# A change to a kernel

A Trainium2 kernel in raw Bass. Each change is traced through the code before it is run; then its result is given, and at the end why.

## The inputs

From the reference program:

~~~python
kernel_name = 'mk_gnn_preln_d2_gnn_r8_c03c21'
~~~

The reference program's inputs, by name, type and shape:

~~~text
x: float32 [50000, 16]
src: int32 [850000]
dst: int32 [850000]
edge_attr_3: float32 [850000, 3]
edge_attr_48: float32 [850000, 48]
edge_type_6: int32 [850000]
L0_gnn_W: float32 [5, 8, 8]
L0_gnn_Bv: float32 [5, 8]
L1_gnn_fc0_w1: float32 [48, 48]
L1_gnn_fc0_b1: float32 [48]
L1_gnn_fc0_w2: float32 [48, 320]
L1_gnn_fc0_b2: float32 [320]
L1_gnn_fc1_w1: float32 [48, 48]
L1_gnn_fc1_b1: float32 [48]
L1_gnn_fc1_w2: float32 [48, 320]
L1_gnn_fc1_b2: float32 [320]
L1_gnn_bn0_gs: float32 [16]
L1_gnn_bn0_bs: float32 [16]
L1_gnn_bn0_gv: float32 [4]
L1_gnn_bn1_gs: float32 [16]
L1_gnn_bn1_bs: float32 [16]
~~~

## The kernel

This version passes the check below. Parts that the changes do not touch are left out, as marked.

~~~python
from contextlib import ExitStack
import numpy as np
import concourse.bass as bass
from concourse import mybir
F32 = mybir.dt.float32
I32 = mybir.dt.int32
U16 = mybir.dt.uint16
BF16 = mybir.dt.bfloat16
ALU = mybir.AluOpType
ACT = mybir.ActivationFunctionType
AX = mybir.AxisListType.X
RMAX = bass.bass_isa.ReduceOp.max
P = 128
TPG = 8
GPT = 4
EPG = P * TPG
REPL = 4
EPS = 1e-5
NS, NV, SH = 16, 4, 3
H = 48
WN = NS * NS + NS * NV
NT = 5
L0 = 8 * NS
ROW_A = 32
ROW_B = NS
COLS_A = 34
COLS_B = NS + 1
LIVE = (COLS_A - 2, COLS_B - 1)
TAB = NV * SH + NS
PIECES = 16
ZW = 1280
def build(nc, N, NG, x, src_cols, dst_cols, typ_cols, vec_cols, src_row, dst_row, attr, turn_no,
          ident, code, spare, columns, node_mask, copy_mask, w_l0, b_l0, w1, b1, w2a, w2b,
          gs0, bs0, gv0, gs1, bs1, out):
    K = x.shape[1] // NS
    NP = P * K
    N0 = N // 8
    K0 = K // 8
    NP0 = P * K0
    TT = NG * TPG
    TURNS = NG // GPT
    PG = NG // PIECES
    XW = K * NS
    def dram(name, shape, dt=F32):
        return nc.dram_tensor(name, shape, dt, kind="Internal").ap()
    z_tab = dram("z_tab", (NP0 * NT, L0))
    z_idx = dram("z_idx", (P, TT), I32)
    side0 = dram("side0", (P, NG * 2 * TPG))
    side = dram("side", (P, NG * 4 * TPG))
    src16 = dram("src16", (NG * EPG,), U16)
    rel16 = dram("rel16", (NG * EPG,), BF16)
    first_d = dram("first_d", (NG,), I32)
    wide_d = dram("wide_d", (NG,), I32)
    h_tab = dram("h_tab", (NP, NS))
    s_tab = dram("s_tab", (NP, TAB))
    h_parts = dram("h_parts", (NP, 3 * NS), BF16)
    s_parts = dram("s_parts", (NP, 3 * TAB), BF16)
    acc0 = [dram(f"acc0_{r}", (NP0 + P, L0)) for r in range(REPL)]
    accA = [dram(f"accA_{r}", (NP + P, ROW_A)) for r in range(REPL)]
    accB = [dram(f"accB_{r}", (NP + P, ROW_B)) for r in range(REPL)]
    with ExitStack() as ctx:
        def sb(name, shape, dt=F32):
            return ctx.enter_context(nc.sbuf_tensor(name, shape, dt))
        def sem(name):
            return ctx.enter_context(nc.semaphore(name))
        xs = sb("xs", [P, XW])
        T = sb("T", [P, K * TAB])
        rcount = sb("rcount", [P, K])
        mask = sb("mask", [P, K])
# ... lines 70 to 74 left out
        cmask = sb("cmask", [P, NS])
        wl = sb("wl", [P, NT * 8])
        bl = sb("bl", [P, NT * 8])
        Mk = sb("Mk", [P, NT * L0])
        w1_sb = [sb(f"w1_{r}", [P, P]) for r in range(2)]
        b1_sb = [sb(f"b1_{r}", [P, 1]) for r in range(2)]
        w2_sb = [sb(f"w2_{r}", [P, 2 * WN]) for r in range(2)]
        bn = sb("bn", [P, 5 * NS])
        stat = sb("stat", [P, 8, 32])
        vmax = sb("vmax", [P, 2])
        last_turn_sb = sb("last_turn_sb", [P, 1], I32)
        first_sb = sb("first_sb", [1, NG], I32)
        wide_sb = sb("wide_sb", [1, NG + 2 * GPT], I32)
        any_wide = sb("any_wide", [1, 1], I32)
        wide_turn = sb("wide_turn", [1, TURNS + 1], I32)
        zero = sb("zero", [P, ZW])
        ARENA = max(20480, K * TAB * 5 // 2, 4 * XW)
        arena = sb("arena", [P, ARENA])
        def carve(sizes):
            views, at = [], 0
            for n in sizes:
                views.append(arena[:, at:at + n])
                at += n
            assert at <= ARENA, at
            return views
        banks = [ctx.enter_context(nc.psum_tensor(f"bank{i}", [P, 512], F32)) for i in range(4)]
        wide = [ctx.enter_context(nc.psum_tensor(f"wide{i}", [P, 2, 512], F32)) for i in range(2)]
# ... lines 102 to 110 left out
        def k16(t):
            return t.rearrange("p (k c) -> p k c", c=NS)
        def per_node(v, w):
            return v.unsqueeze(2).broadcast_to([P, K, w])
        def per_chan(v, w):
            return v.unsqueeze(1).broadcast_to([P, K, w])
        def link(ins):
            chain[0] += 1
            ins.then_inc(c, 1)
            nc.vector.wait_ge(c, chain[0])
        def dve_sqrt(ap):
            nsq[0] += 1
            nc.vector.sem_inc(sqrt_in, 1)
            nc.vector.wait_ge(sqrt_out, nsq[0])
        def wait_past(eng, sem_, count):
            if not isinstance(count, int) or count > 0:
                eng.wait_ge(sem_, count)
        ZEACH = (K0 - 1) // PIECES
        ZFIRST = K0 - PIECES * ZEACH
        x_in = sem("x_in")
        h0_done = sem("h0_done")
        zT_done, zTc_done, z_mm, z_sum, z_out = (sem(s) for s in ("zT_done", "zTc_done", "z_mm", "z_sum", "z_out"))
        pc_in, pc_out = ([sem(f"{w}{u}") for u in range(2)] for w in ("pc_in", "pc_out"))
        pc_done = sem("pc_done")
        pc_sq, pc_root = sem("pc_sq"), sem("pc_root")
        psem, qsem = sem("pc_step"), sem("pc_tail")
        bound_in, bound_red, bound_out = sem("bound_in"), sem("bound_red"), sem("bound_out")
        l0_done = sem("l0_done")
        wide_idx, wide_rows, wide_in, wide_max, row_in = (
            sem(s) for s in ("wide_idx", "wide_rows", "wide_in", "wide_max", "row_in"))
        paced, zh_done = sem("paced"), sem("zh_done")
        y_in, y_used = sem("y_in"), sem("y_used")
        h1_done, h1_out = sem("h1_done"), sem("h1_out")
        rA_done, rB_done = sem("rA_done"), sem("rB_done")
# ... lines 145 to 149 left out
        ZMEM = XW + 2 * P + 2 * NT * L0
        d_p, _, h_p, zTs, zh, zts, bias_row = carve([XW, ARENA - XW - ZMEM, XW, P, P, NT * L0, NT * L0])
        bias_row = bias_row[0:1, :]
        W8 = PG * TPG
# ... lines 154 to 159 left out
            def __init__(b, views):
                b.src, b.dst, b.typ, b.vec, b.side, b.side0, b.zi, b.turn, b.srow, b.drow, b.src16, b.rel16, b.stat = views
                b.src, b.dst, b.typ, b.zi = (t.bitcast(I32) for t in (b.src, b.dst, b.typ, b.zi))
                b.srow, b.drow = b.srow.bitcast(I32), b.drow.bitcast(I32)
                b.src16, b.rel16 = b.src16.bitcast(U16), b.rel16.bitcast(BF16)
                b.first, b.wide = b.stat[:, 4:5].bitcast(I32), b.stat[:, 5:6].bitcast(I32)
        n = len(through)
        pieces = [Piece(v[4:4 + n]), Piece(v[4 + n:])]
# ... lines 168 to 173 left out
        zi = v[4].bitcast(I32).rearrange("p (s t) -> p s t", s=GPT)
# ... lines 175 to 180 left out
        PT = 3 * TPG
# ... lines 182 to 191 left out
        G = v[7].bitcast(BF16).rearrange("p (s e) -> p s e", s=2)
# ... lines 193 to 204 left out
        TP = 4
        KP = K // TP
# ... lines 207 to 245 left out
                r.vec = sem(name + "_vec")
                r.squared = sem(name + "_squared")
                r.msgs = sem(name + "_msgs")
        R0, RA, RB = EdgeLoop("l0", 0), EdgeLoop("a", 1), EdgeLoop("b", 2)
        @block.sync
        def _(sp):
            sp.dma_start(xs[:, :], x).then_inc(x_in, 16)
            n = 0
            for dst_, src_ in ((ident_sb[:, :], ident), (code_sb[:, :], code), (spare0[:, :], spare),
                               (mask[:, :], node_mask), (cmask[:, :], copy_mask), (wl[:, :], w_l0),
                               (bl[:, :], b_l0.partition_broadcast(P)), (w1_sb[0][:, :], w1[0]),
                               (w1_sb[1][:, :], w1[1]), (b1_sb[0][:, :], b1[0]), (b1_sb[1][:, :], b1[1]),
                               (w2_sb[0][:, :], w2a), (w2_sb[1][:, :], w2b),
                               (bn[:, 0:NS], gs0.partition_broadcast(P)), (bn[:, NS:2 * NS], bs0.partition_broadcast(P)),
                               (bn[:, 2 * NS:3 * NS], gs1.partition_broadcast(P)),
                               (bn[:, 3 * NS:4 * NS], bs1.partition_broadcast(P)),
                               (bn[:, 4 * NS:4 * NS + NV], gv0.partition_broadcast(P))):
                sp.dma_start(dst_, src_).then_inc(ld_const, 16)
                n += 1
            assert n == NCONST
            sp.wait_ge(h0_done, 1)
            src_rows = src_row.rearrange("(g e) -> g e", e=EPG)
            dst_rows = dst_row.rearrange("(g e) -> g e", e=EPG)
            def load(q, u):
                b = pieces[u]
                wait_past(sp, pc_done, q - 1)
                sp.dma_start(b.src, src_cols[:, bass.ds(q * W8, W8)]).then_inc(pc_in[u], 16)
                sp.dma_start(b.dst, dst_cols[:, bass.ds(q * W8, W8)]).then_inc(pc_in[u], 16)
                sp.dma_start(b.typ, typ_cols[:, bass.ds(q * W8, W8)]).then_inc(pc_in[u], 16)
                sp.dma_start(b.vec, vec_cols[:, bass.ds(q * 3 * W8, 3 * W8)]).then_inc(pc_in[u], 16)
                sp.dma_start(b.turn, turn_no[:, bass.ds(q * PG, PG)]).then_inc(pc_in[u], 16)
                sp.dma_start(b.srow[0:PG, :], src_rows[bass.ds(q * PG, PG), :]).then_inc(pc_in[u], 16)
                sp.dma_start(b.drow[0:PG, :], dst_rows[bass.ds(q * PG, PG), :]).then_inc(pc_in[u], 16)
            def store(q, u):
                b = pieces[u]
                sp.wait_ge(pc_done, q + 1)
                sp.dma_start(side[:, bass.ds(q * 4 * W8, 4 * W8)], b.side).then_inc(pc_out[u], 16)
                sp.dma_start(side0[:, bass.ds(q * 2 * W8, 2 * W8)], b.side0).then_inc(pc_out[u], 16)
                sp.dma_start(z_idx[:, bass.ds(q * W8, W8)], b.zi).then_inc(pc_out[u], 16)
                sp.dma_start(src16.rearrange("(g e) -> g e", e=EPG)[bass.ds(q * PG, PG), :], b.src16[0:PG, :]).then_inc(pc_out[u], 16)
                sp.dma_start(rel16.rearrange("(g e) -> g e", e=EPG)[bass.ds(q * PG, PG), :], b.rel16[0:PG, :]).then_inc(pc_out[u], 16)
                sp.dma_start(first_d.unsqueeze(1)[bass.ds(q * PG, PG), :], b.first[0:PG, :]).then_inc(pc_out[u], 16)
                sp.dma_start(wide_d.unsqueeze(1)[bass.ds(q * PG, PG), :], b.wide[0:PG, :]).then_inc(pc_out[u], 16)
            def load_store(q, last):
                load(q + 1, 1)
                store(q, 0)
                if not last:
                    load(q + 2, 0)
                store(q + 1, 1)
            load(0, 0)
            load_store(0, False)
            with sp.Fori(1, PIECES // 2 - 1) as h:
                load_store(h * 2, False)
            load_store(PIECES - 2, True)
            for u in range(2):
                sp.wait_ge(pc_out[u], 112 * (PIECES // 2))
            sp.dma_start(first_sb[:, :], first_d.unsqueeze(0)).then_inc(row_in, 16)
            sp.dma_start(wide_sb[:, 0:NG], wide_d.unsqueeze(0)).then_inc(wide_in, 16)
            sp.dma_start(first_i, first_d.partition_broadcast(P)).then_inc(wide_in, 16)
            sp.dma_start(columns_sb, columns).then_inc(wide_in, 16)
            sp.wait_ge(bound_out, 1)
            turns = sp.value_load(last_turn_sb[0:1, 0:1], min_val=2, max_val=TURNS - 1) + 1
            def inputs0(it, wide):
                for s in range(GPT):
                    g = it * GPT + s
                    sp.wait_ge(R0.inputs_free, g + 1)
                    sp.dma_start(zi[:, s, :], z_idx[:, bass.ds(g * TPG, TPG)]).then_inc(R0.ld_idx[s], 16)
                    sp.dma_start(sd0[:, s, :], side0[:, bass.ds(g * 2 * TPG, 2 * TPG)]).then_inc(R0.ld_rest[s], 16)
                    if wide:
                        sp.dma_start(rowb0[:, s, :], dst_row[bass.ds(g * EPG, EPG)].partition_broadcast(P)).then_inc(R0.ld_rest[s], 16)
            sp.wait_ge(R0.set_up, 1)
            with sp.If(sp.value_load(any_wide[0:1, 0:1], min_val=0, max_val=1) > 0):
                with sp.Fori(0, turns) as it:
                    inputs0(it, True)
            with sp.Else():
                with sp.Fori(0, turns) as it:
                    inputs0(it, False)
            sp.wait_ge(l0_done, 1)
            for r in range(REPL):
                sp.dma_start(y_st[r], acc0[r][0:NP0, :].rearrange("(p k) c -> p (k c)", p=P)).then_inc(y_in, 16)
            sp.wait_ge(h1_done, 1)
            sp.dma_start(h_tab.rearrange("(p k) c -> p (k c)", p=P), nb[0]).then_inc(h1_out, 16)
# ... lines 328 to 331 left out
            HE = EPG // 2
            def feed(R, tab, width):
                with sp.Fori(0, TURNS) as it:
                    for s in range(GPT):
# ... lines 336 to 339 left out
                        for j in range(2):
                            sp.dma_start(ea[64 * j:64 * j + H, s, :], attr[:, bass.ds(g * EPG + j * HE, HE)]).then_inc(R.ld_rest[s], 16)
                        sp.dma_start(srow16[:, s, :], src16[bass.ds(g * EPG, EPG)].partition_broadcast(P)).then_inc(R.ld_rest[s], 16)
                        sp.dma_start(drow16[:, s, :], rel16[bass.ds(g * EPG, EPG)].partition_broadcast(P)).then_inc(R.ld_rest[s], 16)
                        sp.dma_start(sd[:, s, :], side[:, bass.ds(g * 4 * TPG, 4 * TPG)]).then_inc(R.ld_rest[s], 16)
                        sp.dma_start(window[:, s, 0:3 * width], tab[bass.ds(first, P), :]).then_inc(R.ld_rest[s], 16)
            def tables(R, acc, st, row, n):
                for q in range(TP):
                    if q:
                        sp.wait_ge(t_used[n], q)
                    for r in range(REPL):
                        sp.dma_start(st[r], acc[r][0:NP, :].rearrange("(p k) c -> p (k c)", p=P)
                                     [:, q * KP * row:(q + 1) * KP * row]).then_inc(t_in[n], 16)
# ... lines 353 to 359 left out
            sp.wait_ge(s_out, 32)
            feed(RB, s_parts, TAB)
            sp.wait_ge(rB_done, 1)
            tables(RB, accB, stB, ROW_B, 1)
            sp.wait_ge(fin, 1)
            sp.dma_start(out, xs[:, :]).then_inc(fin_out, 16)
            sp.wait_ge(fin_out, 16)
        @block.gpsimd
        def _(pool):
            last_row = {rows: pool.to_reg(rows - 1) for rows in sorted({NP0 * NT, NP, NP0 + P, NP + P})}
            def gather(dst_, tab, idx, signal):
                pool.indirect_dma_start(out=dst_, out_offset=None, in_=tab,
                                        in_offset=bass.IndirectOffsetOnAxis(ap=idx, axis=0),
                                        bounds_check=last_row[tab.shape[0]], oob_is_err=True).then_inc(signal, 16)
            def add_rows(tab, src_, idx, signal):
                pool.indirect_dma_start(out=tab, out_offset=bass.IndirectOffsetOnAxis(ap=idx, axis=0),
                                        in_=src_, in_offset=None, bounds_check=last_row[tab.shape[0]],
                                        oob_is_err=True, compute_op=ALU.add).then_inc(signal, 16)
            pool.wait_ge(zero_set, 1)
            n = 0
            for acc in acc0 + accA + accB:
                flat = acc.rearrange("(p k) c -> p (k c)", p=P)
                w = flat.shape[1]
                for a in range(0, w, ZW):
                    b = min(w, a + ZW)
                    pool.dma_start(flat[:, a:b], zero[:, 0:b - a]).then_inc(zeroed, 16)
                    n += 1
            pool.wait_ge(zeroed, 16 * n)
            pool.wait_ge(bound_in, 1)
            pool.partition_all_reduce(vmax[:, 1:2], vmax[:, 0:1], P, RMAX).then_inc(bound_red, 1)
            pool.wait_ge(bound_red, 1)
            pool.tensor_copy(last_turn_sb[:, :], vmax[:, 1:2]).then_inc(bound_out, 1)
            pool.wait_ge(bound_out, 1)
            last_turn = pool.value_load(last_turn_sb[0:1, 0:1], min_val=2, max_val=TURNS - 1)
            R = R0
            pool.wait_ge(z_out, 16 * K0)
            def scatter(R, g, s, acc, rows, idx, between):
                pool.wait_ge(R.out_ready, g + 1)
                pool.wait_ge(R.idx_ready, g + 1)
                for t in range(TPG):
                    wait_past(pool, R.summed[t % REPL], 16 * (TPG // REPL) * g + 16 * (t // REPL))
                    pool.sem_inc(paced, 1)
                    add_rows(acc[t % REPL], rows[:, s, t, :], idx[:, s, t:t + 1], R.summed[t % REPL])
                    between(t)
                pool.sem_inc(R.out_free, 1)
            def fetch0_waits(g, s, turn):
                pool.wait_ge(R.ld_idx[s], 16 * turn + 16)
                pool.wait_ge(R.x_free, g + 1)
                pool.sem_inc(paced, 1)
            def fetch0(s, t):
                gather(zb[:, s, t, 0:L0], z_tab, zi[:, s, t:t + 1], R.gathered[s])
            def body0(it, last):
                for s in range(GPT):
                    g = it * GPT + s
                    ahead = (s + 2) % GPT
                    more = not (last and s + 2 >= GPT)
                    if more:
                        fetch0_waits(g + 2, ahead, it + (s + 2) // GPT)
                    scatter(R, g, s, acc0, out0, ui0, lambda t: fetch0(ahead, t) if more else None)
# ... lines 419 to 459 left out
            def edges(R, tab, width, acc, row, xcols):
                rows = outflat.rearrange("p (s t c) -> p s t c", s=GPT, t=TPG)[:, :, :, 0:row]
                def hand_over(g, s, wide):
                    pool.wait_ge(R.x_copied, g + 1)
                    pool.sem_inc(paced, 1)
                    with pool.If(wide > 0):
                        pool.reg_add(fetched, fetched, 1)
                        n = pool.snap(fetched, min_val=1, max_val=2 * NG)
                        pool.dma_start(di, dst_cols[:, bass.ds(g * TPG, TPG)]).then_inc(wide_idx, 16)
                        pool.wait_ge(wide_idx, 16 * n)
                        pool.sem_inc(paced, 1)
# ... lines 471 to 475 left out
                def body(it, last):
                    wide = pool.value_load(wide_turn[0:1, bass.ds(it + 1, 1)], min_val=0, max_val=1)
                    for s in range(GPT):
                        g = it * GPT + s
                        if not (last and s + 3 >= GPT):
                            hand_over(g + 3, (s + 3) % GPT, wide)
                        scatter(R, g, s, acc, rows, ui, lambda t: None)
# ... lines 483 to 502 left out
        def _(pe):
            pe.wait_ge(h0_done, 1)
            pe.wait_ge(ld_const, 16 * NCONST)
            half = NT * L0 // 2
            def z_tile(k):
                wait_past(pe, zTc_done, k)
                pe.wait_ge(zh_done, k + 1)
                pe.transpose(banks[0][:, 0:P], zh, ident_sb[:, :]).then_inc(zT_done, 1)
                pe.wait_ge(zTc_done, k + 1)
                wait_past(pe, z_sum, 2 * k)
                for i in range(2):
                    pe.matmul(banks[1 + i][:, 0:half], zTs, Mk[:, i * half:(i + 1) * half], start=True, stop=False)
                    pe.matmul(banks[1 + i][:, 0:half], ones[0:1, :], bias_row[:, i * half:(i + 1) * half],
                              start=False, stop=True).then_inc(z_mm, 1)
            z_tile(0)
            with pe.Fori(1, K0) as k:
# ... lines 519 to 521 left out
            R = R0
            def join0(it):
                for s in range(GPT):
                    g = it * GPT + s
                    pe.wait_ge(R.gathered[s], 16 * TPG * it + 16 * TPG)
                    pe.wait_ge(R.S_built, g + 1)
                    wait_past(pe, R.idx_ready, g)
                    for t in range(TPG):
                        last = pe.matmul(banks[t // 3][:, (t % 3) * (L0 + 1):(t % 3 + 1) * (L0 + 1)],
                                         S0[:, s % 2, t * P:(t + 1) * P], zb[:, s, t, :], start=True, stop=True)
                    last.then_inc(R.joined, 1)
            def sum0_window(it):
                for s in range(GPT):
                    g = it * GPT + s
                    pe.wait_ge(R.gathered[s], 16 * TPG * it + 16 * TPG)
                    pe.wait_ge(R.S_built, g + 1)
                    wait_past(pe, R.out_ready, g - 1)
                    for t in range(TPG):
                        last = pe.matmul(banks[s % 2][:, 0:L0], S0[:, s % 2, t * P:(t + 1) * P], zb[:, s, t, 0:L0],
                                         start=(t == 0), stop=(t == TPG - 1))
                    last.then_inc(R.joined, 1)
# ... lines 543 to 551 left out
            def edges(R, cols, width):
                r = R.n - 1
                live = LIVE[r]
                Mp = Mparts[:, 0:3 * TPG * cols].rearrange("p (q t c) -> p q t c", q=3, t=TPG)
                def hidden(g, s, turn):
                    pe.wait_ge(R.ld_rest[s], R.rest * turn + R.rest)
                    wait_past(pe, R.relu, g)
                    pe.matmul(banks[0][:, :], w1_sb[r][:, :], ea[:, s, :],
                              start=True, stop=True).then_inc(R.hid, 1)
                def pick(g, s):
                    pe.wait_ge(R.G_built, g + 1)
                    wait_past(pe, R.x_copied, g)
                    for t in range(TPG):
                        for q in range(3):
                            last = pe.matmul(banks[1][:, t * width:(t + 1) * width], G[:, s % 2, t * P:(t + 1) * P],
                                             window[:, s, q * width:(q + 1) * width], start=(q == 0), stop=(q == 2))
                    last.then_inc(R.picked, 1)
                def weights(g, s, k, first=False):
                    pe.wait_ge(R.relu, g + 1)
                    if not (first and k < 2):
                        pe.wait_ge(R.prod, 4 * g + k - 1)
                    for j in range(2):
                        last = pe.matmul(wide[k % 2][:, j, 0:WN], hT[:, s % 2, k * P:(k + 1) * P],
                                         w2_sb[r][:, j * WN:(j + 1) * WN], start=True, stop=True)
                    last.then_inc(R.weights, 1)
                def join(g, s):
                    pe.wait_ge(R.parted, g + 1)
                    pe.wait_ge(R.S_built, g + 1)
                    wait_past(pe, R.idx_ready, g - 1)
                    for t in range(TPG):
                        for q in range(3):
                            w = cols if q == 0 else live
                            last = pe.matmul(banks[2 + s % 2][:, t * cols:t * cols + w], Sm[:, s % 2, t * P:(t + 1) * P],
                                             Mp[:, q, t, 0:w], start=(q == 0), stop=(q == 2))
                    last.then_inc(R.joined, 1)
# ... lines 587 to 609 left out
            def totals():
                for i in range(2):
                    totals.n += 1
                    pe.wait_ge(part_in, totals.n)
                    pe.matmul(banks[0][:, 0:32], ones[:, :], stat[:, 0, :], start=True, stop=True).then_inc(part_sum, 1)
            totals.n = 0
            edges(RA, COLS_A, NS)
# ... lines 617 to 620 left out
        def _(act):
            def root(ap, bias_done, signal_done):
                act.wait_ge(sqrt_in, bias_done)
                act.activation(ap, ap, ACT.Sqrt).then_inc(signal_done, 1)
            root(small[:, 1, :], 1, sqrt_out)
            act.wait_ge(h0_done, 1)
            def z_copies(k):
                wait_past(act, zT_done, k)
                act.copy(zh, h_p[:, bass.ds(k * P, P)]).then_inc(zh_done, 1)
                act.wait_ge(zT_done, k + 1)
                wait_past(act, z_mm, 2 * k)
                act.copy(zTs, banks[0][:, 0:P]).then_inc(zTc_done, 1)
            z_rows = z_tab.rearrange("(p k t) c -> p k (t c)", p=P, t=NT)
            half = NT * L0 // 2
            def z_leave(k):
                wait_past(act, z_out, 16 * k)
                for i in range(2):
                    act.wait_ge(z_mm, 2 * k + i + 1)
                    act.copy(zts[:, i * half:(i + 1) * half], banks[1 + i][:, 0:half]).then_inc(z_sum, 1)
                act.wait_ge(z_sum, 2 * k + 2)
                act.dma_start(z_rows[:, bass.ds(k, 1), :].rearrange("p a c -> p (a c)"), zts).then_inc(z_out, 16)
            for k in range(ZFIRST):
                z_copies(k)
# ... lines 644 to 652 left out
            R = R0
# ... lines 654 to 674 left out
            def edges(R, cols, row, width, xcols):
# ... lines 676 to 679 left out
                M = Mflat[:, 0:2 * TPG * cols].rearrange("p (s t c) -> p s t c", s=2, t=TPG)
                def relu(g, s, first=False):
                    act.wait_ge(R.hid, g + 1)
                    if not first:
                        act.wait_ge(R.weights, 4 * g - 4)
                    act.activation(hT[:, s % 2, :], banks[0][:, :], ACT.Relu, bias=b1_sb[r][:, :]).then_inc(R.relu, 1)
                def part(g, s, q):
                    if q == 0:
                        act.wait_ge(R.msgs, g + 1)
                        wait_past(act, R.joined, g)
                    else:
                        act.wait_ge(R.rest_left, g + 1)
                    w = cols if q == 0 else live
                    act.copy(Mp[:, q, :, 0:w], M[:, s % 2, :, 0:w]).then_inc(R.cast, 1)
                def distances(g, s, turn, t0):
                    act.wait_ge(R.ld_rest[s], R.rest * turn + R.rest)
                    wait_past(act, R.S_built, g)
                    for t in range(t0, t0 + 4):
                        last = act.activation(dist[:, t * P:(t + 1) * P], srow16[:, s, t * P:(t + 1) * P], ACT.Square,
                                              scale=-1.0, bias=sd[:, s, 24 + t:25 + t])
                    last.then_inc(R.squared, 1)
                def build_S(g, s):
                    act.wait_ge(R.squared, 2 * g + 2)
                    act.sem_inc(R.rows_free, 1)
                    wait_past(act, R.joined, g - 1)
                    act.activation(Sm[:, s % 2, :], dist, ACT.Relu, scale=-2.0, bias=ones[:, 0:1]).then_inc(R.S_built, 1)
                def copy_rows(g, s):
                    act.wait_ge(R.picked, g + 1)
                    act.wait_ge(R.x_free, g + 1)
                    act.copy(xg[:, s, :, xcols:xcols + width],
                             banks[1][:, 0:TPG * width].rearrange("p (t c) -> p t c", c=width)).then_inc(R.x_copied, 1)
                def copy_out(g, s):
                    act.wait_ge(R.joined, g + 1)
                    act.wait_ge(R.out_free, g + 1)
                    ps = banks[2 + s % 2][:, 0:TPG * cols].rearrange("p (t c) -> p t c", c=cols)
                    last = act.copy(outv[:, s, :, 0:NS], ps[:, :, 0:NS])
                    if row == ROW_A:
                        last = act.copy(outv[:, s, :, NS:NS + 13], ps[:, :, 20:33])
                    last.then_inc(R.out_ready, 1)
# ... lines 719 to 753 left out
        def _(dve):
            tt, ts, red = dve.tensor_tensor, dve.tensor_scalar, dve.tensor_reduce
            def norm_relu(src_, dst_, tmp):
                m, rs = small[:, 0, :], small[:, 1, :]
                link(red(m, k16(src_), AX, ALU.add))
                link(ts(m, m, 1.0 / NS, None, ALU.mult))
                link(tt(k16(dst_), k16(src_), per_node(m, NS), ALU.subtract))
                link(tt(tmp, dst_, dst_, ALU.mult))
                link(red(rs, k16(tmp), AX, ALU.add))
                link(ts(rs, rs, 1.0 / NS, EPS, ALU.mult, ALU.add))
                dve_sqrt(rs)
                link(dve.reciprocal(rs, rs))
                link(tt(k16(dst_), k16(dst_), per_node(rs, NS), ALU.mult))
                return ts(dst_, dst_, 0.0, None, ALU.max)
            def split(src_, tmp, parts, w):
                p0, p1, p2 = (parts[:, :, q * w:(q + 1) * w] for q in range(3))
                link(dve.tensor_copy(p0, src_))
                link(tt(tmp, src_, p0, ALU.subtract))
                link(dve.tensor_copy(p1, tmp))
                link(tt(p2, tmp, p1, ALU.subtract))
# ... lines 774 to 776 left out
            dve.wait_ge(x_in, 16)
            dve.wait_ge(ld_const, 16 * NCONST)
            link(tt(Mk[:, :].rearrange("p (w b) -> p w b", b=NS), wl[:, :].unsqueeze(2).broadcast_to([P, NT * 8, NS]),
                    cmask[:, :].unsqueeze(1).broadcast_to([P, NT * 8, NS]), ALU.mult))
            link(dve.tensor_copy(bias_row.rearrange("p (w b) -> p w b", b=NS),
                                 bl[0:1, :].unsqueeze(2).broadcast_to([1, NT * 8, NS])))
            norm_relu(xs[:, :], h_p, d_p).then_inc(h0_done, 1)
            dve.memset(vmax[:, :], 2.0).then_inc(psem, 1)
            STEPS = 23
            g3 = lambda v_, c_: v_.rearrange("p (g t) -> p g t", t=c_)
            def make_piece(q, u, turn):
                b = pieces[u]
                step = [0]
                def pl(ins):
                    step[0] += 1
                    ins.then_inc(psem, 1)
                    dve.wait_ge(psem, STEPS * q + (step[0] + 1))
                wait_past(dve, pc_done, q)
                dve.wait_ge(pc_in[u], 112 * turn + 112)
                wait_past(dve, pc_out[u], 112 * turn)
                sv = g3(b.side, 4 * TPG)
                s0 = g3(b.side0, 2 * TPG)
                pl(tt(shp, b.vec, b.vec, ALU.mult))
                red(rootp, shp.rearrange("p (e c) -> p e c", c=SH), AX, ALU.add).then_inc(pc_sq, 1)
                pl(ts(t1p, b.src, float(N0 - 1), float(NT), ALU.min, ALU.mult))
                pl(ts(t2p, b.typ, 0.0, float(NT), ALU.is_equal, ALU.mult))
                pl(tt(t1p, t1p, t2p, ALU.add))
                pl(tt(t1p, t1p, b.typ, ALU.add))
                pl(ts(b.zi, t1p, -1.0, None, ALU.add))
                pl(dve.tensor_copy(sv[:, :, 24:32], g3(b.src, TPG)))
                pl(dve.tensor_copy(s0[:, :, 0:TPG], g3(b.dst, TPG)))
                pl(ts(t1p, b.dst, spare0[:, 0:1], None, ALU.subtract))
                pl(ts(t2p, b.dst, float(N0), None, ALU.is_lt))
                pl(tt(t1p, t1p, t2p, ALU.mult))
                pl(ts(s0[:, :, TPG:2 * TPG], g3(t1p, TPG), spare0[:, 0:1], None, ALU.add))
# ... lines 812 to 825 left out
                assert step[0] == STEPS, step
                dve.tensor_tensor(vmax[:, 0:1], vmax[:, 0:1], t1p[:, PG:PG + 1], ALU.max).then_inc(qsem, 1)
                dve.reciprocal(rootp, rootp).then_inc(qsem, 1)
                dve.wait_ge(qsem, 2 * q + 2)
                tt(sv[:, :, 0:24].rearrange("p g (t c) -> p g t c", c=SH),
                   b.vec.rearrange("p (g t c) -> p g t c", t=TPG, c=SH),
                   g3(rootp, TPG).unsqueeze(3).broadcast_to([P, PG, TPG, SH]), ALU.mult).then_inc(pc_done, 1)
            make_piece(0, 0, 0)
            make_piece(1, 1, 0)
            with dve.Fori(1, PIECES // 2) as h:
                for u in range(2):
                    make_piece(h * 2 + u, u, h)
            dve.wait_ge(pc_done, PIECES)
            dve.sem_inc(bound_in, 1)
            link(dve.memset(wide_sb[:, NG:NG + 2 * GPT], 0))
            dve.wait_ge(wide_in, 48)
            link(red(wide_turn[:, 0:1], wide_sb[:, 0:3], AX, ALU.max))
            red(wide_turn[:, 1:1 + TURNS], wide_sb[:, 3:3 + NG].rearrange("p (t s) -> p t s", s=GPT),
                AX, ALU.max).then_inc(wide_max, 1)
            link(red(any_wide[:, :], wide_sb[:, 0:NG], AX, ALU.max))
            link(ts(first0, first_i, float(NP0), None, ALU.min))
            for u in range(2):
                dve.wait_ge(pc_out[u], 112 * (PIECES // 2))
            R = R0
            dve.wait_ge(bound_out, 1)
            for s in range(GPT):
                last = dve.tensor_copy(zb[:, s, :, L0], code_sb[:, 0:1].broadcast_to([P, TPG]))
            last.then_inc(R.set_up, 1)
            dve.wait_ge(R.set_up, 1)
            dve.sem_inc(R.x_free, GPT)
            dve.sem_inc(R.inputs_free, GPT)
            turns = dve.value_load(last_turn_sb[0:1, 0:1], min_val=2, max_val=TURNS - 1) + 1
# ... lines 858 to 912 left out
            def edges(R, cols, I, J):
                M = Mflat[:, 0:2 * TPG * cols].rearrange("p (s t c) -> p s t c", s=2, t=TPG)
                round_a = cols == COLS_A
                live = LIVE[R.n - 1]
                def sh_of(s):
                    return sd[:, s, 0:24].rearrange("p (t c) -> p t c", c=SH).unsqueeze(2).broadcast_to([P, TPG, NV, SH])
                def build_G(g, s, turn):
                    dve.wait_ge(R.ld_rest[s], R.rest * turn + R.rest)
                    wait_past(dve, R.picked, g - 1)
                    ts(G[:, s % 2, :], drow16[:, s, :], spare0[:, 2:3], None, ALU.is_equal).then_inc(R.G_built, 1)
                Mp = Mparts[:, 0:3 * TPG * cols].rearrange("p (q t c) -> p q t c", q=3, t=TPG)
                def prepare(g, s):
                    if not round_a:
                        dve.wait_ge(R.x_ready, g + 1)
                        tt(vtmp, xg[:, s, :, 0:NV * SH].rearrange("p t (j c) -> p t j c", c=SH), sh_of(s),
                           ALU.mult).then_inc(R.vec, 1)
                    dve.tensor_copy(home[:, s, :], sd[:, s, 24:32])
                    ts(away[:, s, :], sd[:, s, 24:32], -1.0, spare0[:, 1:2], ALU.mult, ALU.add).then_inc(R.step, 1)
                    if not round_a:
                        dve.wait_ge(R.vec, 2 * g + 1)
                        red(xg[:, s, :, 28:32], vtmp, AX, ALU.add).then_inc(R.vec, 1)
                        dve.wait_ge(R.vec, 2 * g + 2)
                def multiply(g, s, k, first):
                    if k == 0 and round_a:
                        dve.wait_ge(R.x_ready, g + 1)
                    dve.wait_ge(R.weights, 4 * g + k + 1)
                    if not (first and k < 2):
                        dve.wait_ge(R.red, 4 * g + k - 1)
                    tt(prod[:, k % 2].rearrange("p t (j i) -> p t j i", i=I),
                       wide[k % 2][:, :, 0:WN].rearrange("p t (j i) -> p t j i", i=I),
                       xg[:, s, k:TPG:4, 12:12 + I].unsqueeze(2).broadcast_to([P, 2, J, I]),
                       ALU.mult).then_inc(R.prod, 1)
                def reduce_(g, s, k):
                    dve.wait_ge(R.prod, 4 * g + k + 1)
                    red(M[:, s % 2, k:TPG:4, 0:J], prod[:, k % 2].rearrange("p t (j i) -> p t j i", i=I),
                        AX, ALU.add).then_inc(R.red, 1)
                def rest(g, s):
                    dve.wait_ge(R.cast, 2 * g + 1)
                    Ms = M[:, s % 2, :, 0:live]
                    tt(Ms, Ms, Mp[:, 0, :, 0:live], ALU.subtract).then_inc(R.rest_left, 1)
                def last_part(g, s):
                    dve.wait_ge(R.cast, 2 * g + 2)
                    tt(Mp[:, 2, :, 0:live], M[:, s % 2, :, 0:live], Mp[:, 1, :, 0:live],
                       ALU.subtract).then_inc(R.parted, 1)
                def targets(g, s):
                    dve.wait_ge(R.out_ready, g + 1)
                    dve.wait_ge(R.out_free, g + 1)
                    ps = banks[2 + s % 2][:, 0:TPG * cols].rearrange("p (t c) -> p t c", c=cols)
                    dve.scalar_tensor_tensor(out=away[:, s, :], in0=ps[:, :, cols - 1], scalar=code_sb[:, 1:2],
                                             in1=away[:, s, :], op0=ALU.is_gt, op1=ALU.mult).then_inc(R.hop, 1)
                    dve.wait_ge(R.hop, g + 1)
                    tt(ui[:, s, :], away[:, s, :], home[:, s, :], ALU.add).then_inc(R.idx_ready, 1)
# ... lines 965 to 1016 left out
            def add_up(n, st, dst_of, row):
                for q in range(TP):
                    dve.wait_ge(t_in[n], 16 * REPL * (q + 1))
                    for r in range(1, REPL):
                        link(tt(st[0], st[0], st[r], ALU.add))
                    dst_of(q, st[0].rearrange("p (k c) -> p k c", c=row))
                    dve.sem_inc(t_used[n], 1)
# ... lines 1024 to 1026 left out
            def piece_a(q, s_):
                ks = slice(q * KP, (q + 1) * KP)
                rc = rcount[:, ks]
                link(ts(rc, s_[:, :, 28], 1.0, None, ALU.max))
                link(dve.reciprocal(rc, rc))
                link(tt(rc, rc, mask[:, ks], ALU.mult))
                rw = lambda w: rc.unsqueeze(2).broadcast_to([P, KP, w])
                link(tt(Tk[:, ks, 0:12], s_[:, :, NS:NS + 12], rw(12), ALU.mult))
                link(tt(Tk[:, ks, 12:28], s_[:, :, 0:NS], rw(NS), ALU.mult))
            def total(src_, w):
                link(red(stat[:, 0, 0:w], src_.rearrange("p k c -> p c k"), AX, ALU.add))
                dve.sem_inc(part_in, 1)
                pn[0] += 1
                dve.wait_ge(part_sum, pn[0])
            def batch_norm(V, w, first_s, gs, bs, gv):
                sq = sqT[:, 0:K * w].rearrange("p (k c) -> p k c", c=w)
                mean, var, scale = stat[:, 1, 0:w], stat[:, 2, 0:w], stat[:, 3, 0:w]
                S_ = slice(first_s, first_s + NS)
                total(V, w)
                link(ts(mean, banks[0][:, 0:w], 1.0 / N, None, ALU.mult))
                if first_s:
                    link(dve.memset(stat[:, 1, 0:first_s], 0.0))
                link(tt(V, V, per_chan(mean, w), ALU.subtract))
                link(tt(sq, V, V, ALU.mult))
                link(tt(sq, sq, per_node(mask[:, :], w), ALU.mult))
                total(sq, w)
                link(ts(var, banks[0][:, 0:w], 1.0 / N, None, ALU.mult))
                if first_s:
                    link(red(stat[:, 4, 0:NV], stat[:, 2, 0:12].rearrange("p (j c) -> p j c", c=SH), AX, ALU.add))
                    link(ts(stat[:, 4, 0:NV], stat[:, 4, 0:NV], 1.0 / SH, None, ALU.mult))
                    link(dve.tensor_copy(stat[:, 2, 0:12].rearrange("p (j c) -> p j c", c=SH),
                                         stat[:, 4, 0:NV].unsqueeze(2).broadcast_to([P, NV, SH])))
                link(ts(scale, var, EPS, None, ALU.add))
                dve_sqrt(scale)
                link(dve.reciprocal(scale, scale))
                link(tt(stat[:, 3, S_], stat[:, 3, S_], gs, ALU.mult))
                if first_s:
                    link(tt(stat[:, 3, 0:12].rearrange("p (j c) -> p j c", c=SH),
                            stat[:, 3, 0:12].rearrange("p (j c) -> p j c", c=SH),
                            gv.unsqueeze(2).broadcast_to([P, NV, SH]), ALU.mult))
                    link(ts(stat[:, 3, 0:12], stat[:, 3, 0:12], 3.0 ** -0.5, None, ALU.mult))
                link(tt(V, V, per_chan(scale, w), ALU.mult))
                link(tt(V[:, :, S_], V[:, :, S_], per_chan(bs, NS), ALU.add))
# ... lines 1070 to 1077 left out
            Vb = T[:, 0:XW].rearrange("p (k c) -> p k c", c=NS)
            def piece_b(q, s_):
                ks = slice(q * KP, (q + 1) * KP)
                link(tt(Vb[:, ks, :], s_, rcount[:, ks].unsqueeze(2).broadcast_to([P, KP, NS]), ALU.mult))
            add_up(1, stB, piece_b, ROW_B)
            link(ts(T[:, 0:XW], T[:, 0:XW], (NS + NV) ** -0.5, None, ALU.mult))
            batch_norm(Vb, NS, 0, bn[:, 2 * NS:3 * NS], bn[:, 3 * NS:4 * NS], None)
            link(tt(xs[:, :], xs[:, :], T[:, 0:XW], ALU.add))
            dve.sem_inc(fin, 1)
NCONST = 18
def lay_out(i):
    f = np.float32
    a = {k: np.asarray(v) for k, v in i.items()}
    N, E = a["x"].shape[0], a["src"].shape[0]
    K = -(-N // (P * 8)) * 8
    NP = P * K
    step = EPG * PIECES
    EP = -(-E // step) * step
    NG = EP // EPG
    pad = EP - E
    def fill(v, value):
        return np.concatenate([v, np.full((pad,) + v.shape[1:], value, v.dtype)])
    src, dst, typ = fill(a["src"], N), fill(a["dst"], N - 1), fill(a["edge_type_6"], 1)
    if NP == N:
        raise ValueError("needs a padded node")
    cols = lambda v: np.ascontiguousarray(v.reshape(EP // P, P).T)
    vec = fill(a["edge_attr_3"], 0)
    w_t = a["L0_gnn_W"].transpose(2, 0, 1).reshape(8, NT * 8)
    def second(w, b, vec_major):
        w = np.concatenate([w, b[None]])
        wa = w[:, :NS * NS].reshape(-1, NS, NS)
        if vec_major:
            wb = w[:, NS * NS:].reshape(-1, NV, NS)
            full = np.concatenate([wa, wb], 1)
        else:
            wb = w[:, NS * NS:].reshape(-1, NS, NV)
            full = np.concatenate([wa, wb], 2)
        return np.ascontiguousarray(full.transpose(0, 2, 1).reshape(-1, WN))
    def twice(w, rows, columns):
        w = np.pad(w, ((0, rows), (0, columns)))
        z = np.zeros_like(w)
        return np.concatenate([np.concatenate([w, z], 1), np.concatenate([z, w], 1)])
    p = np.arange(P)
    arr = {
        "x": np.concatenate([a["x"], np.zeros((NP - N, NS), f)]).reshape(P, K * NS),
        "src_cols": cols(src), "dst_cols": cols(dst), "typ_cols": cols(typ),
        "vec_cols": np.ascontiguousarray(vec.reshape(EP // P, P, 3).transpose(1, 0, 2).reshape(P, -1)),
        "src_row": src, "dst_row": dst,
        "attr": np.ascontiguousarray(fill(a["edge_attr_48"], 0).T),
        "turn_no": np.tile((np.arange(NG) // GPT).astype(f), (P, 1)),
        "ident": np.eye(P, dtype=f),
        "code": np.stack([3.0 ** (64 - p), 2 * 3.0 ** (64 - p)], 1).astype(f),
        "spare": np.stack([NP // 8 + p, NP + p, p], 1).astype(f),
        "columns": np.tile(p.astype(f), (P, 1)),
        "node_mask": (np.arange(NP) < N).astype(f).reshape(P, K),
        "copy_mask": (p[:, None] % NS == np.arange(NS)[None]).astype(f),
        "w_l0": np.repeat(w_t, NS, axis=0),
        "b_l0": a["L0_gnn_Bv"].reshape(-1),
        "w1": np.stack([twice(a[f"L1_gnn_fc{r}_w1"], 64 - H, 64 - H) for r in (0, 1)]),
        "b1": np.stack([np.tile(np.concatenate([a[f"L1_gnn_fc{r}_b1"], np.ones(1, f), np.zeros(63 - H, f)]), 2)
                        for r in (0, 1)])[:, :, None],
        "w2a": twice(second(a["L1_gnn_fc0_w2"], a["L1_gnn_fc0_b2"], False), 63 - H, 0),
        "w2b": twice(second(a["L1_gnn_fc1_w2"], a["L1_gnn_fc1_b2"], True), 63 - H, 0),
        "gs0": a["L1_gnn_bn0_gs"], "bs0": a["L1_gnn_bn0_bs"], "gv0": a["L1_gnn_bn0_gv"],
        "gs1": a["L1_gnn_bn1_gs"], "bs1": a["L1_gnn_bn1_bs"],
    }
    return {k: np.ascontiguousarray(v) for k, v in arr.items()}, N, NG, K
def kernel(**inputs):
    import concourse.bacc as bacc
    from concourse.bass_utils import run_bass_kernel_spmd
    arrays, N, NG, K = lay_out(inputs)
    nc = bacc.Bacc("TRN2", target_bir_lowering=False, num_devices=1)
    aps = {k: nc.dram_tensor("in_" + k, v.shape, mybir.dt.from_np(v.dtype), kind="ExternalInput").ap()
           for k, v in arrays.items()}
    out = nc.dram_tensor("out_x", (P, K * NS), F32, kind="ExternalOutput").ap()
    build(nc, N, NG, out=out, **aps)
    r = run_bass_kernel_spmd(nc, [{"in_" + k: v for k, v in arrays.items()}], core_ids=[0])
    return r.results[0]["out_x"].reshape(P * K, NS)[:N]
~~~

## The check

Each version is built for the chip and then run in the instruction-level simulator with its race detector on. The run must end, and the outputs must be finite and agree with the reference within bounds. A version can fail by a data race, a semaphore race, a deadlock, NaN or inf, wrong values, a read of memory that it has not written, or a refusal by the build. The simulator fills memory that was never written with NaN and refuses most reads of bytes that still belong to an earlier tile. The race detector takes semaphore waits and drains, with what follows from them, as order. Queue order serves between TensorE's matmuls and transposes, except in the row-tile case below; on another engine it does not order a compute instruction's write after an earlier compute instruction's read, whatever the distance. It also counts as data races, when nothing orders them, two engines on one PSUM bank and 32-partition quadrant, reads included; two matmuls from different row tiles of one tiling mode into one bank and quadrant; and two Pool instructions in which different Q7 cores both read or both write the same 16 partitions, the cores being counted from each operand's start partition. A wait on an engine's compute instruction covers its earlier compute instructions. Most reads of SBUF or PSUM bytes last written under another tensor's name are refused, padding included.

## Change 1, to the kernel above

~~~diff
--- before.py
+++ after.py
@@ -29,7 +29,7 @@
 TAB = NV * SH + NS
 PIECES = 16
 ZW = 1280
-def build(nc, N, NG, x, src_cols, dst_cols, typ_cols, vec_cols, src_row, dst_row, attr, turn_no,
+def build(nc, N, NG, x, src_cols, dst_cols, typ_cols, vec_cols, src_row, dst_row, attr, turn_no, z_row_no,
           ident, code, spare, columns, node_mask, copy_mask, w_l0, b_l0, w1, b1, w2a, w2b,
           gs0, bs0, gv0, gs1, bs1, out):
     K = x.shape[1] // NS
@@ -44,7 +44,8 @@
     def dram(name, shape, dt=F32):
         return nc.dram_tensor(name, shape, dt, kind="Internal").ap()
     z_tab = dram("z_tab", (NP0 * NT, L0))
-    z_idx = dram("z_idx", (P, TT), I32)
+    z_idx_rows = dram("z_idx", (P * PIECES, PG * TPG), I32)
+    z_idx = z_idx_rows.rearrange("(p q) w -> p (q w)", p=P)
     side0 = dram("side0", (P, NG * 2 * TPG))
     side = dram("side", (P, NG * 4 * TPG))
     src16 = dram("src16", (NG * EPG,), U16)
@@ -88,6 +89,7 @@
         any_wide = sb("any_wide", [1, 1], I32)
         wide_turn = sb("wide_turn", [1, TURNS + 1], I32)
         zero = sb("zero", [P, ZW])
+        zrow = sb("zrow", [P, PIECES], I32)
         ARENA = max(20480, K * TAB * 5 // 2, 4 * XW)
         arena = sb("arena", [P, ARENA])
         def carve(sizes):
@@ -132,6 +134,8 @@
         zT_done, zTc_done, z_mm, z_sum, z_out = (sem(s) for s in ("zT_done", "zTc_done", "z_mm", "z_sum", "z_out"))
         pc_in, pc_out = ([sem(f"{w}{u}") for u in range(2)] for w in ("pc_in", "pc_out"))
         pc_done = sem("pc_done")
+        zi_stored = sem("zi_stored")
+        zi_out = [sem(f"zi_out{u}") for u in range(2)]
         pc_sq, pc_root = sem("pc_sq"), sem("pc_root")
         psem, qsem = sem("pc_step"), sem("pc_tail")
         bound_in, bound_red, bound_out = sem("bound_in"), sem("bound_red"), sem("bound_out")
@@ -252,7 +256,7 @@
             sp.dma_start(xs[:, :], x).then_inc(x_in, 16)
             n = 0
             for dst_, src_ in ((ident_sb[:, :], ident), (code_sb[:, :], code), (spare0[:, :], spare),
-                               (mask[:, :], node_mask), (cmask[:, :], copy_mask), (wl[:, :], w_l0),
+                               (mask[:, :], node_mask), (zrow[:, :], z_row_no), (cmask[:, :], copy_mask), (wl[:, :], w_l0),
                                (bl[:, :], b_l0.partition_broadcast(P)), (w1_sb[0][:, :], w1[0]),
                                (w1_sb[1][:, :], w1[1]), (b1_sb[0][:, :], b1[0]), (b1_sb[1][:, :], b1[1]),
                                (w2_sb[0][:, :], w2a), (w2_sb[1][:, :], w2b),
@@ -281,7 +285,6 @@
                 sp.wait_ge(pc_done, q + 1)
                 sp.dma_start(side[:, bass.ds(q * 4 * W8, 4 * W8)], b.side).then_inc(pc_out[u], 16)
                 sp.dma_start(side0[:, bass.ds(q * 2 * W8, 2 * W8)], b.side0).then_inc(pc_out[u], 16)
-                sp.dma_start(z_idx[:, bass.ds(q * W8, W8)], b.zi).then_inc(pc_out[u], 16)
                 sp.dma_start(src16.rearrange("(g e) -> g e", e=EPG)[bass.ds(q * PG, PG), :], b.src16[0:PG, :]).then_inc(pc_out[u], 16)
                 sp.dma_start(rel16.rearrange("(g e) -> g e", e=EPG)[bass.ds(q * PG, PG), :], b.rel16[0:PG, :]).then_inc(pc_out[u], 16)
                 sp.dma_start(first_d.unsqueeze(1)[bass.ds(q * PG, PG), :], b.first[0:PG, :]).then_inc(pc_out[u], 16)
@@ -298,7 +301,8 @@
                 load_store(h * 2, False)
             load_store(PIECES - 2, True)
             for u in range(2):
-                sp.wait_ge(pc_out[u], 112 * (PIECES // 2))
+                sp.wait_ge(pc_out[u], 96 * (PIECES // 2))
+                sp.wait_ge(zi_out[u], 16 * (PIECES // 2))
             sp.dma_start(first_sb[:, :], first_d.unsqueeze(0)).then_inc(row_in, 16)
             sp.dma_start(wide_sb[:, 0:NG], wide_d.unsqueeze(0)).then_inc(wide_in, 16)
             sp.dma_start(first_i, first_d.partition_broadcast(P)).then_inc(wide_in, 16)
@@ -313,6 +317,7 @@
                     sp.dma_start(sd0[:, s, :], side0[:, bass.ds(g * 2 * TPG, 2 * TPG)]).then_inc(R0.ld_rest[s], 16)
                     if wide:
                         sp.dma_start(rowb0[:, s, :], dst_row[bass.ds(g * EPG, EPG)].partition_broadcast(P)).then_inc(R0.ld_rest[s], 16)
+            sp.wait_ge(zi_stored, 1)
             sp.wait_ge(R0.set_up, 1)
             with sp.If(sp.value_load(any_wide[0:1, 0:1], min_val=0, max_val=1) > 0):
                 with sp.Fori(0, turns) as it:
@@ -366,7 +371,7 @@
             sp.wait_ge(fin_out, 16)
         @block.gpsimd
         def _(pool):
-            last_row = {rows: pool.to_reg(rows - 1) for rows in sorted({NP0 * NT, NP, NP0 + P, NP + P})}
+            last_row = {rows: pool.to_reg(rows - 1) for rows in sorted({NP0 * NT, NP, NP0 + P, NP + P, P * PIECES})}
             def gather(dst_, tab, idx, signal):
                 pool.indirect_dma_start(out=dst_, out_offset=None, in_=tab,
                                         in_offset=bass.IndirectOffsetOnAxis(ap=idx, axis=0),
@@ -384,6 +389,14 @@
                     b = min(w, a + ZW)
                     pool.dma_start(flat[:, a:b], zero[:, 0:b - a]).then_inc(zeroed, 16)
                     n += 1
+            for q in range(PIECES):
+                pool.wait_ge(pc_done, q + 1)
+                pool.indirect_dma_start(out=z_idx_rows, out_offset=bass.IndirectOffsetOnAxis(ap=zrow[:, q:q + 1], axis=0),
+                                        in_=pieces[q % 2].zi, in_offset=None,
+                                        bounds_check=last_row[P * PIECES], oob_is_err=True).then_inc(zi_out[q % 2], 16)
+            for u in range(2):
+                pool.wait_ge(zi_out[u], 16 * (PIECES // 2))
+            pool.sem_inc(zi_stored, 1)
             pool.wait_ge(zeroed, 16 * n)
             pool.wait_ge(bound_in, 1)
             pool.partition_all_reduce(vmax[:, 1:2], vmax[:, 0:1], P, RMAX).then_inc(bound_red, 1)
@@ -793,7 +806,8 @@
                     dve.wait_ge(psem, STEPS * q + (step[0] + 1))
                 wait_past(dve, pc_done, q)
                 dve.wait_ge(pc_in[u], 112 * turn + 112)
-                wait_past(dve, pc_out[u], 112 * turn)
+                wait_past(dve, pc_out[u], 96 * turn)
+                wait_past(dve, zi_out[u], 16 * turn)
                 sv = g3(b.side, 4 * TPG)
                 s0 = g3(b.side0, 2 * TPG)
                 pl(tt(shp, b.vec, b.vec, ALU.mult))
@@ -845,7 +859,8 @@
             link(red(any_wide[:, :], wide_sb[:, 0:NG], AX, ALU.max))
             link(ts(first0, first_i, float(NP0), None, ALU.min))
             for u in range(2):
-                dve.wait_ge(pc_out[u], 112 * (PIECES // 2))
+                dve.wait_ge(pc_out[u], 96 * (PIECES // 2))
+                dve.wait_ge(zi_out[u], 16 * (PIECES // 2))
             R = R0
             dve.wait_ge(bound_out, 1)
             for s in range(GPT):
@@ -1084,7 +1099,7 @@
             batch_norm(Vb, NS, 0, bn[:, 2 * NS:3 * NS], bn[:, 3 * NS:4 * NS], None)
             link(tt(xs[:, :], xs[:, :], T[:, 0:XW], ALU.add))
             dve.sem_inc(fin, 1)
-NCONST = 18
+NCONST = 19
 def lay_out(i):
     f = np.float32
     a = {k: np.asarray(v) for k, v in i.items()}
@@ -1124,6 +1139,7 @@
         "vec_cols": np.ascontiguousarray(vec.reshape(EP // P, P, 3).transpose(1, 0, 2).reshape(P, -1)),
         "src_row": src, "dst_row": dst,
         "attr": np.ascontiguousarray(fill(a["edge_attr_48"], 0).T),
+        "z_row_no": np.arange(P * PIECES, dtype=np.int32).reshape(P, PIECES),
         "turn_no": np.tile((np.arange(NG) // GPT).astype(f), (P, 1)),
         "ident": np.eye(P, dtype=f),
         "code": np.stack([3.0 ** (64 - p), 2 * 3.0 ** (64 - p)], 1).astype(f),
~~~

### Trace

1. Hunks in order.
- `build` gains `z_row_no`.
- `z_idx` becomes the view `"(p q) w -> p (q w)"` of `z_idx_rows`, shape (P*PIECES, PG*TPG), I32.
- New SBUF `zrow` [P, 16] I32.
- New semaphores `zi_stored`, `zi_out[0]` and `zi_out[1]`.
- The constant list gains `zrow`; `NCONST` goes from 18 to 19.
- `store` on sync loses the `z_idx` DMA, leaving six.
- Final sync waits become 96*8 on `pc_out[u]` plus 16*8 on `zi_out[u]`.
- Sync waits on `zi_stored` before the layer 0 inputs.
- Pool gets one more bound register, 16 indirect scatters, each after a `pc_done` wait, two `zi_out` waits and an increment.
- DVE waits in `make_piece` and after the pieces follow suit.
- The host adds an int32 array of row numbers.

2. Is the layout the same as before? W8 = PG*TPG, and TT = NG*TPG = 16*W8, because `lay_out` rounds the edges to EPG*PIECES. Row p*16+q, column w of `z_idx_rows` is element p*TT + q*W8 + w, which is `z_idx[p, q*W8+w]`. `zrow[p, q]` is p*16+q by the reshape of arange(2048). Piece 0 on partition 0 goes to row 0, piece 7 on partition 3 to row 55, piece 15 on partition 127 to row 2047. The removed store wrote exactly those bytes.

3. Bounds. `last_row[P * PIECES]` is a register with 2047, and the largest index is 127*16+15 = 2047. If 2048 coincided with another table size, the set would merge the two with the same value. The source, `pieces[q % 2].zi`, is [P, W8] I32 from the bitcast in `Piece`, and a destination row holds W8 I32 elements. No cast occurs. The scatter is issued from Pool, where the Trainium skill puts indirect DMAs. Each DMA names 128 distinct rows, so the warning about repeated indices within one scatter does not apply.

4. Who fills `zrow` before the first scatter? Sync's constant DMA increments `ld_const`. Old list length: ident, code, spare, mask, cmask, wl, bl, two w1, two b1, two w2, five bn = 18. With `zrow` it is 19, so `assert n == NCONST` holds. Pool has no wait of its own on `ld_const`. Its `pool.wait_ge(pc_done, q + 1)` starts at 1, however, and DVE increments `pc_done` only after `dve.wait_ge(ld_const, 16 * NCONST)`. That wait needs all 304, hence the landed `zrow`, and the chain carries the order.

5. Is `b.zi` complete at the scatter? `pl(ts(b.zi, ...))` increments `psem` and DVE waits for it. The last instruction of the piece then increments `pc_done`. Pool for q=0 waits for 1, for q=7 for 8, for q=15 for 16. The write is ordered before the DMA read.

6. Is `b.zi` overwritten too early? Piece 0 and piece 1 have turn 0, with no wait needed. Piece 2 (u=0, turn 1) waits `pc_out[0]` >= 96 and `zi_out[0]` >= 16, which is scatter 0. Piece 8 (turn 4) waits 384 and 64, four stores of six and scatters 0, 2, 4, 6. Piece 15 (u=1, turn 7) waits 672 and 112, scatters 1 through 13. `load` writes src, dst, typ, vec, turn, srow and drow, not zi, which is its own view. The overwrite side is closed.

7. Could two DMAs in flight blur `zi_out[u]`? Scatter q is issued after `pc_done` q+1, and DVE reached that only after `zi_out[u]` showed q-2 complete. One DMA per semaphore is in flight. Final waits of 128 equal 8*16, the whole total. For `pc_out[u]`, store q follows `pc_done` q+1, again after 96*turn was met, and the six increments total 96 per piece. No intermediate threshold can be met by later increments.

8. Do neighbouring scatters collide in DRAM? Scatter q and q+1 use different semaphores and nothing orders them. The Trainium skill says nothing orders DMAs across engines, so both can be in flight. Their rows are p*16+q and p*16+q+1, disjoint residues modulo 16. Plain writes, with `compute_op` absent, touch no common byte. A detector that counted the full table as written by each scatter would object, but the actual accesses are disjoint. This remains the riskiest place.

9. Reader of `z_idx`. Sync's `inputs0` DMA reads it after `sp.wait_ge(zi_stored, 1)`. Pool increments that after both `zi_out[u]` reached 128, the full completion counts. Sync also waits both itself. The view has the same tensor name, "z_idx".

10. Arena reuse after the pieces. `first_i` and `columns_sb` are written by sync after its waits on both counters. DVE's writes to `zb` and `R.inputs_free` increments follow its own waits for 96*8 and 16*8. Sync's `zi` loads wait `R0.inputs_free`. No scatter source is still being read.

11. Deadlock? Pool now stands at `pc_done` before `zeroed`, `bound_in` and the reduction. DVE piece q needs `zi_out` of piece q-2, issued by Pool at `pc_done` q-1, already reached. Before that Pool needs `zero_set`, whose setter is left out, and the zeroing issues. DVE's pieces need sync loads, ACT roots (partly left out) and stores. In the printed lines none waits on `bound_out`, `zi_stored` or a later Pool step. Sync's final waits need scatter 15, issued at `pc_done` 16, which needs no sync step beyond the loads and the earlier pieces' stores. `bound_in` comes after `pc_done` 16, and Pool arrives after its own waits. No cycle appears.

12. PE waits `ld_const` through `NCONST`, so 19 follows everywhere it is named. `aps` supplies `z_row_no` by keyword, and its int32 array matches `zrow`. Growth in SBUF is 64 bytes per partition. PSUM is untouched. Parts of `make_piece`, `body0_window` and `edges` are left out and are not judged.

13. Weighing: no certain fault follows from the lines. The riskiest new access is the overlapping pair of scatters into `z_idx_rows`, closed by the values of `zrow`, distinct for each q. The overwrite of `b.zi` is closed by `wait_past(dve, zi_out[u], 16 * turn)`. The forecast is a pass, with a data race between adjacent scatters as the chief remaining risk, should the detector take the entire table as each one's target.

Verdict before the run: it passes the check (chance of passing: 69 in 100).

### Result

The version passed the check. It also gave the right result on a Trainium2 chip.

## Why change 1 passed

A near version failed with a data race:

~~~text
RaceCondition: Single-core race (core 0)
WRITE(arena) without proper synchronization with prior op READ(arena) that updates zi_out1 to 128, but this WRITE only waited on zi_out1 >= 112. Both are SDMA packets (numbered per (queue, engine) ring, over the whole run, in the order their producers registered them): prior is packets on SWDGE queue 0 (qPoolDynamic) engines 0,1,2,3,4,5,6,7,8,9,10,11,12,13,14,15 (#95 on engine 0); current is packets on HWDGE queue of SP (qSPDynamicHW) engines 0,1,2,3,4,5,6,7,8,9,10,11,12,13,14,15 (#231 on engine 0): different DMA queues, and nothing but a waited semaphore orders packets across queues. Remedy:  [cut]
[cut]
~~~

From that version to this one:

~~~diff
--- before.py
+++ after.py
@@ -303,4 +303,5 @@
             for u in range(2):
                 sp.wait_ge(pc_out[u], 96 * (PIECES // 2))
+                sp.wait_ge(zi_out[u], 16 * (PIECES // 2))
             sp.dma_start(first_sb[:, :], first_d.unsqueeze(0)).then_inc(row_in, 16)
             sp.dma_start(wide_sb[:, 0:NG], wide_d.unsqueeze(0)).then_inc(wide_in, 16)
~~~

The easiest place to break is the end of the piece phase. Scatter 15 reads `pieces[1].zi`, which lies in `arena`, and sync then loads `first_i` and `columns_sb`. The old store of `b.zi` was counted in `pc_out[u]`, so `112 * (PIECES // 2)` covered its read. The scatter now runs from Pool and counts in `zi_out`, so sync needs `sp.wait_ge(zi_out[u], 16 * (PIECES // 2))`, which is 128.

The near version lacks only that line. Its message says the prior `READ(arena)` brings `zi_out1` to 128, while the SP write had waited only for 112. That 112 fits the code: sync waits for `pc_done` 16 in the last store, and DVE reaches it after `wait_past(dve, zi_out[u], 16 * turn)` with turn 7. It covers odd scatters 1 to 13, not 15. `pc_done` shows that the indices were computed, not that the scatter has read them.

The write is likely `first_i` or `columns_sb`; the carve lines are left out and the message names only `arena`. Sync's `zi_stored` wait comes too late for these loads. The deciding rule, that only a waited semaphore orders packets across queues, is in the message; the Trainium skill's DMA page also makes the completion semaphore the author's ordering. The near version was not run on a chip.

The trace in hindsight. The forecast was right. Step 10 decided it: it places sync's writes of `first_i` and `columns_sb` after both counters, which is exactly what the near version lacks. It gives this one line and does not work out the 112 against 128 gap, although step 6 has the 112. That these views lie in `arena` rests on left-out carve lines.

Recounted: 19 constants give 304; piece 15 waits 672 and 112; eight scatters per parity give 128; `zrow` adds 64 bytes per partition.

Step 8's doubt, whether the detector would take the whole table as each scatter's target, is settled for the simulator: no race was reported. Step 13 ranks that doubt above the arena reuse, the place where the near version failed. Step 11 leaned on partly left-out ACT lines; the run ended.

To carry over. When a DMA that reads a shared buffer moves to another queue and semaphore, find every later writer of that buffer, the DMA loads after the loop included, and check that each is ordered after the last DMA that reads the bytes it writes, for example by a wait, its own or through a chain of waits, for the new semaphore's count at that DMA. A compute counter that only gates the DMA's issue, or a wait two pieces behind, leaves the last read uncovered.
